# Decoder block with self-attention, cross-attention and two mixture-of-experts layers

A Trainium2 kernel in raw Bass, and a series of changes to it. Each change is traced through the code, then its result is given.

The kernel gives each engine its own instruction stream, and semaphores with counted thresholds order the streams. SP moves weights, head stacks and the output by DMA. PE writes the eight PSUM banks with scores, transposes, values and expert projections, while ACT takes exponentials, gelus and many PSUM copies. DVE reduces maxima and combines expert results, and Pool splits maxima and does small elementwise work on SBUF. Self-attention runs as a software pipeline over heads, with scores rotating through banks 0 to 5 and BANK_V and BANK_M holding values and transposes; the last expert layer runs the first two experts with their halves interleaved and the rest in a loop with two weight slots.

## The inputs

The reference program's inputs, by name, type and shape:

~~~text
x: float32 [8, 128, 128]
ctx_768: float32 [8, 120, 96]
L0_attn_W_qkv: float32 [768, 128]
L0_attn_W_proj: float32 [128, 256]
L0_attn_lambda_q1: float32 [8]
L0_attn_lambda_q2: float32 [8]
L0_attn_lambda_k1: float32 [8]
L0_attn_lambda_k2: float32 [8]
L0_xattn_Wq: float32 [128, 128]
L0_xattn_bq: float32 [128]
L0_xattn_Wk: float32 [96, 128]
L0_xattn_bk: float32 [128]
L0_xattn_Wv: float32 [96, 128]
L0_xattn_bv: float32 [128]
L0_ffn_router_w: float32 [128, 8]
L0_ffn_w1: float32 [8, 128, 512]
L0_ffn_w2: float32 [8, 512, 128]
L1_attn_Wqkv: float32 [16, 128, 24]
L1_attn_bqkv: float32 [16, 24]
L1_attn_Wout: float32 [128, 128]
L1_attn_bout: float32 [128]
L1_xattn_w_q: float32 [128, 1024]
L1_xattn_w_kv: float32 [96, 2048]
L1_xattn_w_out: float32 [1024, 128]
L1_xattn_b_out: float32 [128]
L1_ffn_router_w: float32 [128, 16]
L1_ffn_router_b: float32 [16]
L1_ffn_w1: float32 [16, 128, 256]
L1_ffn_b1: float32 [16, 256]
L1_ffn_w2: float32 [16, 256, 128]
L1_ffn_b2: float32 [16, 128]
~~~

## The kernel

This version passes the check below. Parts that the changes do not touch are left out, as marked.

~~~python
from contextlib import ExitStack
import numpy as np
import concourse.bass as bass
from concourse import mybir
F32 = mybir.dt.float32
BF16 = mybir.dt.bfloat16
F32R = mybir.dt.float32r
I32 = mybir.dt.int32
ALU = mybir.AluOpType
ACT = mybir.ActivationFunctionType
AX = mybir.AxisListType
P = 128
B = 8
T = B * P
HALF = T // 2
L = 120
CD = 96
NH = 16
HD = 8
XD = 64
PAIRS = NH // 2
E0 = 8
F0 = 512 // P
E1 = 16
TOPK = 4
F1 = 256 // P
PARTS = 3
QUAD = 32
PIECES = 2
HEAD_BITS = -4096
EPS = 1e-5
RING = 8
LOADS = 3
LEAD = (6, 4, 2, 5, 4)
AHEAD_KEYS = 6
FIRST_KEYS = 2
BIG = -1e30
BANK_M0, BANK_M1, BANK_S, BANK_T, BANK_O = 0, 1, 2, 4, 6
BANK_V, BANK_M = 6, 7
BANK_PART = (BANK_M0, BANK_M1, BANK_O, BANK_O + 1)
C_ID, C_TRI, C_COSQ, C_SINQ, C_COSK, C_SINK, C_CS, C_CT = (P * n for n in range(8))
C_IOTA = 8 * P
C_R8 = C_IOTA + T
C_R16 = C_R8 + B * E0
C_EOFF = C_R16 + B * E1
C_SLOT = C_EOFF + B * E0
C_ALL = C_SLOT + E0
C_PICK = C_ALL
C_HOST = C_PICK + 4 * P
def constant_table():
    t = np.zeros((P, C_HOST), np.float32)
    n = np.arange(P)
    t[:, C_ID:C_ID + P] = np.eye(P)
    t[:, C_TRI:C_TRI + P] = n[:, None] <= n[None, :]
    inv = (1.0 / np.float32(10000.0) ** (np.arange(0, 2 * HD, 2, dtype=np.float32) / np.float32(2 * HD)))
    angle = (n.astype(np.float32)[None, :] * inv.astype(np.float32)[:, None]).astype(np.float32)
    cos, sin = np.tile(np.cos(angle), (NH, 1)), np.tile(np.sin(angle), (NH, 1))
    scale = HD ** -0.5
    t[:, C_COSQ:C_COSQ + P], t[:, C_SINQ:C_SINQ + P] = cos * scale, sin * scale
    t[:, C_COSK:C_COSK + P], t[:, C_SINK:C_SINK + P] = cos, sin
    t[:, C_CS:C_CS + P] = np.where(n[None, :] > n[:, None], BIG, 0.0)
    t[:, C_CT:C_CT + P] = np.where(n[:, None] > n[None, :], BIG, 0.0)
    t[:, C_IOTA:C_IOTA + T] = np.arange(T)[None, :]
    t[:, C_R8:C_R8 + B * E0] = (np.arange(B * E0) % 8 != 0)[None, :]
    t[:, C_R16:C_R16 + B * E1] = (np.arange(B * E1) % E1 != 0)[None, :]
    t[:, C_EOFF:C_EOFF + B * E0] = (np.arange(B * E0) // B * P)[None, :]
# ... lines 67 to 72 left out
    def __init__(self, count):
        order = [("s", v, h) for v in range(2) for h in range(2)]
        for n in range(count):
            order += [("t", n, 0), ("t", n, 1)]
            if n + 2 < count:
                order += [("s", n + 2, 0), ("s", n + 2, 1)]
        self.order, self.at = order, {use: p for p, use in enumerate(order)}
    def first_bank(self, kind, v, h):
        return 2 * (self.at[kind, v, h] % 3)
    def earlier(self, kind, v, h):
        p = self.at[kind, v, h]
        return self.order[p - 3] if p >= 3 else None
class Chain:
    def __init__(self, eng, sem):
        self.eng, self.sem, self.n = eng, sem, 0
    def __call__(self, ins):
        ins.then_inc(self.sem, 1)
        self.n = self.n + 1
    def wait(self):
        self.eng.wait_ge(self.sem, self.n)
    def enter(self, i, first, stride):
        self.entered, self.stride = self.n, stride
        self.n = (i - first) * stride + self.entered
    def leave(self, times):
        self.n = self.entered + times * self.stride
def decoder_kernel(nc, d, out):
    with ExitStack() as ctx:
        def sb(name, shape, dt=F32):
            return ctx.enter_context(nc.sbuf_tensor(name, shape, dt))
        def sem(name):
            return ctx.enter_context(nc.semaphore(name))
        ps = ctx.enter_context(nc.psum_tensor("ps", [P, 8, 512], F32))
        con = sb("con", [P, C_ALL])
        identb, trib, onesb, causS, causT = (sb(n, [P, P], BF16) for n in ("identb", "trib", "onesb", "causS", "causT"))
        one = sb("one", [P, 1])
        xres = sb("xres", [P, B, P])
# ... lines 109 to 119 left out
        with nc.sbuf_tensor("late", [P, 2, 4, HALF], F32R) as late:
# ... lines 121 to 130 left out
        with nc.sbuf_tensor("near", [P, 2, 4, HALF], F32R) as near:
# ... lines 132 to 151 left out
        def area(at, *shape, dt=F32, rows=P):
            n = int(np.prod(shape)) * (2 if dt == BF16 else 4) // 4
            a = arena[0:rows, at:at + n]
            if dt == BF16:
                a = a.bitcast(BF16)
            names = "abcd"[:len(shape)]
            return a.rearrange(f"p ({' '.join(names)}) -> p {' '.join(names)}",
                               **dict(zip(names[1:], shape[1:]))) if len(shape) > 1 else a
# ... lines 160 to 178 left out
        def keys_E(n, half):
            cols = slice(half * 480, (half + 1) * 480)
            if n < 4:
                return kA[:, n, cols]
            if n < AHEAD_KEYS:
                at = 2 * (n - 4) + half
                return kB[:, at] if at < 3 else wqk0[:].rearrange("p a b -> p (a b)")[:, 0:480]
            return kE[:, n - AHEAD_KEYS, cols]
# ... lines 187 to 189 left out
        def vE(n):
            if n < 4:
                return area(9216 + n * T, B, P, rows=L)
            return before[0:L, (n - 4) * T:(n - 3) * T].rearrange("p (b n) -> p b n", b=B)
# ... lines 194 to 199 left out
        ROW = 4 * HALF
        KEYS = PIECES * P * ROW
        stacks = nc.dram_tensor("stacks", [2 * KEYS], F32, kind="Internal")
        ident = con[:, C_ID:C_ID + P]
        fill = onesb[:].unsqueeze(1).to_broadcast([P, 4, P])
        def bank(n, k=1):
            return ps[:, n, :] if k == 1 else ps[:, n:n + k, :].rearrange("p a b -> p (a b)")
        def tiles(ap, n, w):
            return ap[:, 0:n * w].rearrange("p (a b) -> p a b", b=w)
        maxima_bank = bank(BANK_M)[:, 0:P]
        def pair_of(turns, kind, v, h):
            first = turns.first_bank(kind, v, h)
            return ps[:, first:first + 2, :].rearrange("p a (t n) -> p (a t) n", n=P)
        def place(v, count):
            return v // (count // 2), v % (count // 2) // 2, v % 2
        def over(ap, n):
            return ap.unsqueeze(1).to_broadcast([ap.shape[0], n, ap.shape[1]])
        def half_of(ap, half):
            return ap[:, 4 * half:4 * half + 4, :]
        def early(n, k):
            return isinstance(n, int) and n < k
        def late_head(n, count):
            return isinstance(n, int) and n >= count
        def along(ap, n):
            return ap.unsqueeze(2).to_broadcast([ap.shape[0], ap.shape[1], n])
# ... lines 225 to 256 left out
        A, D = Heads("a", 0), Heads("d", NH // RING)
# ... lines 258 to 279 left out
        def _(sp):
            def load(dst, src, signal):
                sp.dma_start(dst, src).then_inc(signal, 16)
# ... lines 283 to 311 left out
            def heads(a, first, count, total):
                for v in range(first, first + count):
                    if v >= RING:
                        sp.wait_ge(a.st, 2 * (v - RING + 1))
                    load_stacks(a, v, total)
            def keep_queries(c, p):
                sp.dma_start(bass.AP(stacks, p * P * ROW + c * T, [[ROW, P], [1, T]]), rope[:, 2 * c + 1 - p, :]).then_inc(A.kept, 16)
            def keep_keys(c, p):
                sp.dma_start(bass.AP(stacks, KEYS + p * ROW + c * T, [[2 * ROW, P], [1, T]]), rope[:, 4 + 2 * c + 1 - p, :]
                             ).then_inc(A.kept, 16)
# ... lines 322 to 350 left out
            for p, (queries, keys) in enumerate(((D.hi, D.hi), (D.qlo, D.klo))):
                sp.wait_ge(queries, 1)
                sp.dma_start(bass.AP(stacks, p * P * ROW, [[T, P], [1, T]]), rope[:, 1 - p, :]).then_inc(D.kept, 16)
                sp.wait_ge(keys, 2 - p)
                sp.dma_start(bass.AP(stacks, KEYS + p * ROW, [[2 * ROW, PAIRS * HD], [T, 2], [1, T]]), rope[:, 3 - p, :]
                             ).then_inc(D.kept, 16)
            sp.wait_ge(D.kept, 16 * 4)
            heads(D, 0, PAIRS, PAIRS)
            def weights(pair, slot):
                sp.dma_start(wE[:, slot, :], d["wqE"][:, bass.ds(pair * P, P)]).then_inc(e_w[slot], 16)
            weights(0, 0)
            weights(1, 1)
            sp.wait_ge(D.y, 2)
            sp.dma_start(woE, d["woE"]).then_inc(e_wo, 16)
            with sp.Fori(0, PAIRS // 2 - 1) as i:
                pair = [sp.snap(i * 2 + (u + 2)) for u in range(2)]
                projected = [sp.snap(i * 4 + 2 * (u + 1)) for u in range(2)]
                for u in range(2):
                    sp.wait_ge(e_q, projected[u])
                    weights(pair[u], u)
            def up_weights(e, slot):
                sp.dma_start(w1s[:, slot, :], d["w1b"][bass.ds(e, 1), :, :]).then_inc(g_w1[slot], 16)
                sp.dma_start(b1s[:, slot, :], d["b1"][bass.ds(e, 1), :, :]).then_inc(g_w1[slot], 16)
            def down_weights(e, slot):
                sp.dma_start(w2s[:, slot, :, :], d["w2b"][bass.ds(e, 1), :, :, :]).then_inc(g_w2[slot], 16)
            for e in range(2):
                up_weights(e, e)
                down_weights(e, e)
            with sp.Fori(0, E1 // 2 - 1) as i:
                nxt = [sp.snap(i * 2 + (u + 2)) for u in range(2)]
                done = [sp.snap(i * 8 + 6 + 2 * u) for u in range(2)]
                used = [sp.snap(i * 4 + 2 * (u + 1)) for u in range(2)]
                for u in range(2):
                    sp.wait_ge(g_gelu, done[u])
                    up_weights(nxt[u], u)
                    sp.wait_ge(g_dn, used[u])
                    down_weights(nxt[u], u)
            for half in range(2):
                sp.wait_ge(ln_out, 2 * 5 + half + 1)
                sp.dma_start(out[:, 4 * half:4 * half + 4, :], xres[:, 4 * half:4 * half + 4, :]).then_inc(g_out, 16)
            sp.wait_ge(g_out, 32)
        @block.gpsimd
        def _(pool):
            for n, (tile, value) in enumerate((
                    (onesb[:], 1.0), (one[:], 1.0), (mhalf[:], -0.5), (vB[:, :, P:P + 1], 1.0), (vs[:], 0.0),
                    (vs[:, :, :, 16:17], 1.0))):
                nc.gpsimd.memset(tile, value).then_inc(fixed, 1)
                pool.wait_ge(fixed, n + 1)
            pch = Chain(pool, pchain)
            def sum_rotary(n, turn):
                pool.wait_ge(A.mul, turn)
                nc.gpsimd.tensor_tensor(rope[:, 2 * n, :], rope[:, 2 * n, :], rope[:, 2 * n + 1, :],
                                        ALU.subtract if n % 2 == 0 else ALU.add).then_inc(A.full, 1)
            def low_piece(a, n, turn):
                pool.wait_ge(a.hi, turn)
                nc.gpsimd.tensor_tensor(rope[:, 2 * n, :], rope[:, 2 * n, :], rope[:, 2 * n + 1, :], ALU.subtract
                                        ).then_inc(a.qlo, 1)
            def values(a, v, count):
                c, m, half = place(v, count)
                wide = 16 if a is A else 8
                at = 64 * m + (0 if a is A else 8 * c)
                tiles_of = vall[:, 4 * half:4 * half + 4, 64 * m:64 * m + 64].rearrange("p b (j d) -> p j b d", j=4)
                if a is D:
                    tiles_of = tiles_of[:, :, :, 8 * c:8 * c + 8]
                nc.gpsimd.tensor_copy(vs[:, v % 2, :, 0:wide].rearrange("p (j b) d -> p j b d", j=4), tiles_of).then_inc(a.vs, 1)
            def split_maxima(a, v):
                pool.wait_ge(a.mhi, v + 1)
                nc.gpsimd.tensor_tensor(mparts[:, v % 2, :, 16:32], over(negm[:, v % 2, :], 4), mparts[:, v % 2, :, 0:16],
                                        ALU.subtract).then_inc(a.msplit, 1)
            def add_outputs(v):
                c, m, half = place(v, NH)
                pool.wait_ge(A.div, v + 1)
                second = ot[:, half]
                pch(nc.gpsimd.tensor_tensor(second, second, along(lams[:, 5:6].to_broadcast([P, 16]), 16), ALU.mult))
                pch.wait()
                both = oall[:, 4 * half:4 * half + 4, 64 * m:64 * m + 64].rearrange("p b (j d) -> p j b d", j=4)
                nc.gpsimd.tensor_tensor(both, both, second.rearrange("p (j b) d -> p j b d", j=4), ALU.add).then_inc(A.norm, 1)
            def heads(a, count):
                pool.wait_ge(a.vall, 4 if a is A else 2)
                split_maxima(a, 0)
                split_maxima(a, 1)
                for n in range(count + 2):
# ... lines 433 to 436 left out
                    if n + 2 < count:
                        split_maxima(a, n + 2)
                    if a is A and n - 2 >= NH // 2:
                        add_outputs(n - 2)
            sum_rotary(0, 1)
# ... lines 442 to 446 left out
            def rsqrt(k, half):
                s = slice(4 * half, 4 * half + 4)
                pool.wait_ge(ln_var, 2 * k + half + 1)
                pch(nc.gpsimd.tensor_scalar(rstd[:, s], mv[:, s, 1], EPS, None, ALU.add))
                pch.wait()
                nc.gpsimd.tensor_tensor(rstd[:, s], rstd[:, s], mhalf[:, s], ALU.pow).then_inc(ln_rstd, 1)
            def add_bias(k, bias):
                pool.wait_ge(ln_xT, 2 * k)
                pool.wait_ge(ln_out, 2 * k)
                nc.gpsimd.tensor_tensor(xres[:], xres[:], over(bias[:], B), ALU.add).then_inc(resb, 1)
            heads(A, NH)
            rsqrt(0, 0)
# ... lines 459 to 475 left out
            def pair_norm(n, slot):
                for g in range(4):
                    pool.wait_ge(e_rz, n * 4 + g + 1)
                    weights = probs[:, slot, 4 * g:4 * g + 4, 0:L]
                    nc.gpsimd.tensor_tensor(weights, weights, along(rzE[:, slot, 4 * g:4 * g + 4], L), ALU.mult
                                            ).then_inc(e_norm, 1)
# ... lines 482 to 489 left out
        def _(pe):
            mm = nc.tensor.matmul
            def keep_busy(count, at):
                for _ in range(count):
                    mm(bank(at), onesb[:], fill, start=True, stop=True)
            def free_banks(a, kind, n):
                for h in range(2):
                    old = a.use.earlier(kind, n, h)
                    if old is not None:
                        pe.wait_ge(a.max if old[0] == "s" else a.exp, 2 * old[1] + old[2] + 1)
            def head_banks(a, kind, n, causal, mask):
                free_banks(a, kind, n)
                banks = [bank(a.use.first_bank(kind, n, j // 2) + j % 2) for j in range(4)]
                if causal:
                    for o in banks:
                        mm(tiles(o, 4, P), identb[:], over(mask[:], 4), start=True, stop=False)
                return banks
            def scores(a, n, causal):
                q, k = queries_of[n % RING], keys_of[n % RING]
                banks = head_banks(a, "s", n, causal, causS)
                for b in range(4):
                    cols = slice(b * P, (b + 1) * P)
                    for j in range(4):
                        rows = slice(QUAD * j, QUAD * j + QUAD)
                        last = mm(banks[j][:, cols], q[rows, cols], k[rows, cols], start=not causal, stop=not causal or b == 3)
                        if b == 3 and j % 2 == 1:
                            last.then_inc(a.s, 1)
            def scores_t(a, n, causal):
                q, k = queries_of[n % RING], keys_of[n % RING]
                banks = head_banks(a, "t", n, causal, causT)
                pe.wait_ge(a.mc, n + 1)
                for b in range(4):
                    cols = slice(b * P, (b + 1) * P)
                    for j in range(4):
                        rows = slice(QUAD * j, QUAD * j + QUAD)
                        mm(banks[j][:, cols], k[rows, cols], q[rows, cols], start=not causal, stop=False)
                    for j in range(4):
                        rows = slice(QUAD * j, QUAD * j + QUAD)
                        last = mm(banks[j][:, cols], pick[rows, b, :], mT[rows, n % 2, :], start=False, stop=not causal or b == 3)
                        if b == 3 and j % 2 == 1:
                            last.then_inc(a.st, 1)
            def head_maxima(a, n):
                pe.wait_ge(a.msplit, n + 1)
                if n >= 1:
                    pe.wait_ge(a.mc, n)
                if n >= 3:
                    pe.wait_ge(a.div, n - 2)
                nc.tensor.transpose(maxima_bank, mparts[:, n % 2].rearrange("p a b -> p (a b)"), ident).then_inc(a.mt, 1)
            def head_values(a, n, part):
                if part == 0:
                    pe.wait_ge(a.vs, n + 1)
                    if n >= 1:
                        pe.wait_ge(a.ot, n)
                pe.wait_ge(a.exp, 2 * n + part + 1)
                for t in range(8 * part, 8 * part + 8):
                    j, k = divmod(t, 4)
                    last = mm(bank(BANK_V)[32 * k:32 * k + 32, j * P:(j + 1) * P], vs[:, n % 2, t, :], probs[:, n % 2, t, :],
                              start=True, stop=True)
                if part == 1:
                    last.then_inc(a.pv, 1)
            def head_token(a, n, count):
                pe.wait_ge(a.ot, n + 1)
                pe.wait_ge(a.mc, min(n + 3, count))
                if a is A and n + 2 > FIRST_KEYS:
                    pe.wait_ge(ka_copied, min(n + 2 - FIRST_KEYS, 2 * AHEAD_KEYS))
                if n >= 1:
                    pe.wait_ge(a.div, n)
                for k in range(4):
                    last = nc.tensor.transpose(bank(BANK_M)[:, k * P:(k + 1) * P], outT[:, k * P:(k + 1) * P], ident)
                last.then_inc(a.to, 1)
            def keys_ahead(n, pair, half):
                if pair == 0 and half == 0:
                    pe.wait_ge(ld_d, 16 * 11)
                pe.wait_ge(A.mc, n + 2)
                pe.wait_ge(A.div, n - 1)
                mm(bank(BANK_M)[:, 0:480], wkA[:, pair * P:(pair + 1) * P], ctxT[:, half * 480:(half + 1) * 480],
                   start=True, stop=True).then_inc(ka_made, 1)
            def heads(a, count, causal):
                def loaded(n):
                    pe.wait_ge(a.stack[n % RING], (a.turns + n // RING + 1) * 16 * LOADS)
                for n in range(2):
                    loaded(n)
                    scores(a, n, causal)
                    keep_busy(LEAD[n], BANK_V)
                head_maxima(a, 0)
                keep_busy(LEAD[2], BANK_V)
                for n in range(count + 2):
                    if n < count:
                        scores_t(a, n, causal)
                    if n == 0:
                        keep_busy(LEAD[3], BANK_V)
                    if n >= 2:
                        head_token(a, n - 2, count)
                    if 0 <= n - 1 < count:
                        head_values(a, n - 1, 0)
                    if n + 2 < count:
                        loaded(n + 2)
                        scores(a, n + 2, causal)
                    if n + 1 < count:
                        head_maxima(a, n + 1)
                    if n == 0:
                        keep_busy(LEAD[4], BANK_V)
                    if 0 <= n - 1 < count:
                        head_values(a, n - 1, 1)
                    if a is A and 0 <= n - FIRST_KEYS < 2 * AHEAD_KEYS:
                        keys_ahead(n, *divmod(n - FIRST_KEYS, 2))
            def finish(a, chunks, w):
                keep_busy(5, BANK_T)
                pe.wait_ge(a.norm, PAIRS)
                per = 4 // chunks
                banks = (BANK_S, BANK_S + 1, BANK_T, BANK_T + 1)
                for g in range(B // per):
                    for k in range(per):
                        for c in range(chunks):
                            o = bank(banks[g])[:, (k * chunks + c) * P:(k * chunks + c + 1) * P]
                            last = nc.tensor.transpose(o, oall[:, g * per + k, c * P:(c + 1) * P], ident)
                    last.then_inc(a.post, 1)
                for half in range(2):
                    pe.wait_ge(a.postc, (half + 1) * B // per // 2)
                    for k in range(4):
                        b = 4 * half + k
                        for c in range(chunks):
                            last = mm(bank(BANK_O + half)[:, k * P:(k + 1) * P], oT[:, b, c, :],
                                      w[:, c, :] if chunks == 2 else w[:],
                                      start=c == 0, stop=c == chunks - 1)
                    last.then_inc(a.y, 1)
            def to_feature_half(k, half, first=BANK_M0):
                pe.wait_ge(ln_out, 2 * k + half + 1)
                for j in range(4):
                    last = nc.tensor.transpose(bank(first + half)[:, j * P:(j + 1) * P], xres[:, 4 * half + j, :], ident)
                last.then_inc(ln_tp, 1)
            def to_feature(k):
                for half in range(2):
                    to_feature_half(k, half)
            pe.wait_ge(fixed, 1)
            keep_busy(9, BANK_M0)
            pe.wait_ge(ld_a, 32)
            for t in range(4):
                for half in range(2):
                    if t == 0 and half == 1:
                        pe.wait_ge(ld_h, 16)
                    last = mm(bank(2 * t + half), wqk0[:, t, :], xT[:, half * HALF:(half + 1) * HALF],
                              start=True, stop=True)
                last.then_inc(A.qk, 1)
            pe.wait_ge(ld_b, 16)
            pe.wait_ge(A.mul, 2)
            for g in range(4):
                for k in range(2):
                    b = 2 * g + k
                    last = mm(bank(g)[:, k * 256:(k + 1) * 256], xT[:, b * P:(b + 1) * P], wv0[:], start=True, stop=True)
                last.then_inc(A.vps, 1)
            pe.wait_ge(ld_x, 16 * 7)
            pe.wait_ge(A.mul, 4)
            for half in range(2):
                mm(bank(4 + half)[:, 0:480], wkB[:], ctxT[:, half * 480:(half + 1) * 480],
                   start=True, stop=True).then_inc(bkv, 1)
            for half in range(2):
                for k in range(4):
                    b = 4 * half + k
                    last = mm(bank(6 + half)[0:L, k * P:(k + 1) * P], ctxT[:, b * L:(b + 1) * L], wvB[:],
                              start=True, stop=True)
                last.then_inc(bkv, 1)
            pe.wait_ge(A.vall, 4)
            keep_busy(4, BANK_M0)
            pe.wait_ge(bkvc, 4)
            pe.wait_ge(fixed, 6)
            pe.wait_ge(tables, 5)
            heads(A, NH, causal=False)
            finish(A, 2, wproj0)
            keep_busy(10, BANK_T)
            to_feature(0)
            for half in range(2):
                pe.wait_ge(ln_xT, half + 1)
                mm(bank(BANK_S + half), wqB[:], xT[:, half * HALF:(half + 1) * HALF], start=True, stop=True).then_inc(b_q, 1)
            kb = before[:, 0:960]
            for half in range(2):
# ... lines 666 to 693 left out
            mm(bank(BANK_S + 1)[:, 0:B * E0], trib[:], smb[:, 0, :], start=True, stop=False)
            mm(bank(BANK_S + 1)[:, 0:B * E0], onesb[:], smb[:, 1, :], start=False, stop=True).then_inc(f_cnt, 1)
            pe.wait_ge(f_slot, 1)
            keep_busy(5, BANK_M0)
# ... lines 698 to 752 left out
            def project_late_keys(k):
                if k > 0:
                    pe.wait_ge(e_kc, 2 * k)
                for half in range(2):
                    mm(bank(BANK_T + half)[:, 0:480], wkL[:, k * P:(k + 1) * P], ctxT[:, half * 480:(half + 1) * 480],
                       start=True, stop=True).then_inc(e_k, 1)
            pe.wait_ge(f_r, 2)
            for t in range(2):
# ... lines 761 to 778 left out
            def project_queries(n, slot):
                for half in range(2):
                    if n >= 2:
                        pe.wait_ge(e_oc, 2 * (n - 2) + half + 1)
                    mm(bank(BANK_O + half), wE[:, slot, :], xT[:, half * HALF:(half + 1) * HALF],
                       start=True, stop=True).then_inc(e_q, 1)
            def pair_scores(n, slot, half):
                first = (BANK_S, BANK_M0)[half]
# ... lines 787 to 807 left out
            def pair_values(n, slot):
                for half in range(2):
                    pe.wait_ge(e_ptc, n * 4 + 2 * half + 2)
                    if n >= 1:
                        pe.wait_ge(e_oc, n * 2 + half - 1)
                    for b in range(4 * half, 4 * half + 4):
                        for j in range(2):
                            last = mm(bank(BANK_O + half)[64 * j:64 * j + 64, b % 4 * P:(b % 4 + 1) * P],
                                      vE(n)[:, b, 64 * j:64 * j + 64], ptE[:, slot, 8 * half + 4 * j + b % 4, :], start=True, stop=True)
                    last.then_inc(e_pv, 1)
            def pair_step(n, slot, turn, last=False):
                if not last:
                    pe.wait_ge(e_w[1 - slot], (turn + slot) * 16)
                    project_queries(n + 1, 1 - slot)
# ... lines 822 to 829 left out
            for n in range(AHEAD_KEYS, PAIRS):
                project_values(n, (BANK_S, BANK_T)[n - AHEAD_KEYS])
            keep_busy(3, BANK_M0)
            to_feature_half(3, 0)
            keep_busy(2, BANK_M0 + 1)
            to_feature_half(3, 1)
            pe.wait_ge(ln_xT, 8)
# ... lines 837 to 842 left out
            def project_out(at, half, blocks, pairs):
                for k in blocks:
                    b = 4 * half + k
                    for p in pairs:
                        last = mm(bank(at)[:, k * P:(k + 1) * P], otall[:, p, b * P:(b + 1) * P], woE[:, p, :],
                                  start=p == pairs[0], stop=p == pairs[-1])
                return last
            OLDER, NEWER = range(0, PAIRS - 2), range(PAIRS - 2, PAIRS)
            for n in range(PAIRS - 1):
                pair_step(n, n % 2, n // 2 + 1)
            pe.wait_ge(e_wo, 16)
            pe.wait_ge(e_oc, 2 * (PAIRS - 2))
            pe.wait_ge(e_sub, 4 * PAIRS - 1)
            project_out(BANK_M0, 0, (0, 1), OLDER)
            pair_weights(PAIRS - 1, 1, 0)
            pair_weights(PAIRS - 1, 1, 1)
            project_out(BANK_M0, 0, (2,), OLDER)
            pair_weights(PAIRS - 1, 1, 2)
            pair_weights(PAIRS - 1, 1, 3)
            project_out(BANK_M0, 0, (3,), OLDER).then_inc(e_y, 1)
            pair_values(PAIRS - 1, 1)
            pe.wait_ge(e_sub, 4 * PAIRS)
            pe.wait_ge(e_oc, 2 * PAIRS - 1)
            project_out(BANK_S, 0, range(4), NEWER).then_inc(e_y, 1)
            pe.wait_ge(e_oc, 2 * PAIRS)
            project_out(BANK_M1, 1, (0, 1, 2), range(PAIRS))
            to_feature_half(4, 0, BANK_O)
            project_out(BANK_M1, 1, (3,), range(PAIRS)).then_inc(e_y, 1)
            def up_half(e, slot, turn, half):
                pe.wait_ge(g_w1[slot], turn * 32)
                for f in range(F1):
                    u = F1 * half + f
                    if early(e, 2) and e == 1:
                        pe.wait_ge(g_gelu, F1 * 2 * half + f + 1)
                    elif not early(e, 1):
                        pe.wait_ge(g_gelu, e * 4 + u - 3)
                    mm(bank(BANK_S + u), w1s[:, slot, f * P:(f + 1) * P], xT[:, half * HALF:(half + 1) * HALF],
                       start=True, stop=True).then_inc(g_up, 1)
            def up(e, slot, turn):
                for half in range(2):
                    up_half(e, slot, turn, half)
            def down(e, slot, turn, first=False):
                banks = (BANK_M0, BANK_O)[slot]
                pe.wait_ge(g_w2[slot], turn * 16)
                for half in range(2):
                    pe.wait_ge(g_gelu, e * 4 + 2 * half + 2 if not early(e, 1) or half == 0 else 6)
                    if not first:
                        pe.wait_ge(g_acc, e * 2 + half - 1)
                    for k in range(4):
                        b = 4 * half + k
                        for f in range(F1):
                            last = mm(bank(banks + half)[:, k * P:(k + 1) * P], hid1[:, slot, f, b * P:(b + 1) * P],
                                      w2s[:, slot, f, :], start=f == 0, stop=f == F1 - 1)
                    last.then_inc(g_dn, 1)
            pe.wait_ge(ln_xT, 8 + 1)
            up_half(0, 0, 1, 0)
            up_half(1, 1, 1, 0)
            keep_busy(4, BANK_T)
            to_feature_half(4, 1, BANK_O)
            pe.wait_ge(ln_xT, 8 + 2)
            up_half(0, 0, 1, 1)
            for b in range(B):
                last = mm(bank(BANK_O)[:, b * E1:(b + 1) * E1], xT[:, b * P:(b + 1) * P], rw1[:], start=True, stop=True)
            last.then_inc(g_log, 1)
            down(0, 0, 1, first=True)
            up_half(1, 1, 1, 1)
            pe.wait_ge(g_c, 1)
# ... lines 910 to 917 left out
            for half in range(2):
                for k in range(4):
                    b = 4 * half + k
                    last = mm(bank(BANK_O + half)[:, k * P:(k + 1) * P], oT[0:E1, b, 0, :], b2s[:], start=True, stop=True)
                last.then_inc(g_b2, 1)
            pe.wait_ge(g_acc, 2)
            down(1, 1, 1, first=True)
            with pe.Fori(1, E1 // 2 - 1) as i:
                for u in range(2):
# ... lines 927 to 932 left out
        def _(act):
            ach = Chain(act, achain)
            def fn(o, i, f, **kw):
                return nc.scalar.activation(o, i, f, **kw)
            def heads(a, count):
                def exponentials(n, h):
                    act.wait_ge(a.st, 2 * n + h + 1)
                    if h == 0 and n >= 2:
                        act.wait_ge(a.pv, n - 1)
                    fn(probs[:, n % 2, 8 * h:8 * h + 8, :], pair_of(a.use, "t", n, h), ACT.Exp).then_inc(a.exp, 1)
                def copy_maxima(n):
                    act.wait_ge(a.mt, n + 1)
                    fn(mT[:, n % 2, :], maxima_bank, ACT.Copy).then_inc(a.mc, 1)
                def copy_outputs(n):
                    act.wait_ge(a.pv, n + 1)
                    if n >= 1:
                        act.wait_ge(a.to, n)
                    fn(outT[:], bank(BANK_V), ACT.Copy).then_inc(a.ot, 1)
                copy_maxima(0)
                for n in range(count + 1):
# ... lines 953 to 966 left out
            def finish(a, chunks):
                per = 4 // chunks
                banks = (BANK_S, BANK_S + 1, BANK_T, BANK_T + 1)
                for g in range(B // per):
                    act.wait_ge(a.post, g + 1)
                    o = oT[:, g * per:(g + 1) * per, 0:chunks, :]
                    fn(o, bank(banks[g]).rearrange("p (a b c) -> p a b c", b=chunks, c=P), ACT.Copy).then_inc(a.postc, 1)
            def feature_copy(k, half, first=BANK_M0):
                act.wait_ge(ln_tp, 2 * k + half + 1)
                fn(xT[:, half * HALF:(half + 1) * HALF], bank(first + half), ACT.Copy).then_inc(ln_xT, 1)
            def feature_copies(k):
                for half in range(2):
                    feature_copy(k, half)
            def table_of(f):
                ach(fn(lams[:, 7:8], one[:], f))
                ach.wait()
# ... lines 983 to 985 left out
            def values(g):
                act.wait_ge(A.vps, g + 1)
                fn(vall[:, 2 * g:2 * g + 2, :], bank(g).rearrange("p (a b) -> p a b", a=2), ACT.Copy).then_inc(A.vall, 1)
# ... lines 989 to 998 left out
            for half in range(2):
                act.wait_ge(bkv, 2 + half + 1)
                fn(vB[0:L, 4 * half:4 * half + 4, 0:P], tiles(bank(6 + half)[0:L, :], 4, P), ACT.Copy).then_inc(bkvc, 1)
            heads(A, NH)
            finish(A, 2)
# ... lines 1004 to 1008 left out
            for half in range(2):
                act.wait_ge(b_pt, half + 1)
                fn(probs[0:L, 1, 4 * half:4 * half + 4, :], tiles(bank(BANK_S + half)[0:L, :], 4, P), ACT.Copy).then_inc(b_ptc, 1)
            for half in range(2):
                act.wait_ge(ln_out, 2 + half + 1)
# ... lines 1014 to 1027 left out
            def hi_part(q):
                act.wait_ge(f_dn, 2 * q + 2)
                fn(epart[:, 0, 2 * q:2 * q + 2, :], tiles(bank(BANK_PART[q]), 2, P), ACT.Copy).then_inc(f_ehi, 1)
            def mid_part(q):
                act.wait_ge(f_erest, q + 1)
                fn(epart[:, 1, 2 * q:2 * q + 2, :], eout[:, 2 * q:2 * q + 2, :], ACT.Copy).then_inc(f_emid, 1)
# ... lines 1034 to 1047 left out
            def copy_values(n, first):
                for half in range(2):
                    act.wait_ge(e_v, n * 2 + half + 1)
                    fn(vE(n)[:, 4 * half:4 * half + 4, :], tiles(bank(first + half)[0:L, :], 4, P),
                       ACT.Copy).then_inc(e_vc, 1)
# ... lines 1053 to 1056 left out
            def copy_queries(n, slot):
                for half in range(2):
                    act.wait_ge(e_q, n * 2 + half + 1)
                    if n >= 2:
                        act.wait_ge(e_s, 4 * (n - 2) + 2 * half + 2)
                    fn(qE[:, slot, 4 * half:4 * half + 4, :], tiles(bank(BANK_O + half), 4, P),
                       ACT.Copy, scale=XD ** -0.5).then_inc(e_qa, 1)
            def copy_late_keys(k):
                for half in range(2):
                    act.wait_ge(e_k, 2 * k + half + 1)
                    fn(keys_E(AHEAD_KEYS + k, half), bank(BANK_T + half)[:, 0:480], ACT.Copy).then_inc(e_kc, 1)
            def pair_exps(n, slot, g):
                act.wait_ge(e_sub, n * 4 + g + 1)
                tile = probs[:, slot, 4 * g:4 * g + 4, 0:L]
                fn(tile, tile, ACT.Exp).then_inc(e_exp, 1)
            def pair_weights(n, slot, g):
                act.wait_ge(e_pt, n * 4 + g + 1)
                if g == 0 and not early(n, 2):
                    act.wait_ge(e_pv, 2 * (n - 1))
                fn(ptE[:, slot, 4 * g:4 * g + 4, :], tiles(bank(BANK_T + g % 2)[0:L, :], 4, P), ACT.Copy).then_inc(e_ptc, 1)
            def pair_outputs(n, half):
                act.wait_ge(e_pv, n * 2 + half + 1)
                fn(otall[:, n, half * HALF:(half + 1) * HALF], bank(BANK_O + half), ACT.Copy).then_inc(e_oc, 1)
# ... lines 1080 to 1108 left out
            def gelus(e, slot, halves=(0, 1), made=None):
                for half in halves:
                    for f in range(F1):
                        u = F1 * half + f
                        act.wait_ge(g_up, e * 4 + u + 1 if made is None else made + f + 1)
                        if u == 0 and made is None:
                            act.wait_ge(g_dn, e * 2 - 2)
                        fn(hid1[:, slot, f, half * HALF:(half + 1) * HALF], bank(BANK_S + u), ACT.Gelu,
                           bias=b1s[:, slot, f:f + 1]).then_inc(g_gelu, 1)
            feature_copy(4, 0, BANK_O)
            for e in range(2):
# ... lines 1120 to 1126 left out
            for half in range(2):
                act.wait_ge(g_ct, half + 1)
                fn(oT[0:E1, 4 * half:4 * half + 4, 0, :], tiles(bank(BANK_O + half)[0:E1, :], 4, P), ACT.Copy).then_inc(g_ctc, 1)
            with act.Fori(1, E1 // 2) as i:
                for u in range(2):
# ... lines 1132 to 1134 left out
        def _(dve):
            dch = Chain(dve, dchain)
            tt, ts, stt = nc.vector.tensor_tensor, nc.vector.tensor_scalar, nc.vector.scalar_tensor_tensor
            def link(ins):
                dch(ins)
                dch.wait()
            def heads(a, count, finish_head):
                def maxima(n, h):
                    dve.wait_ge(a.s, 2 * n + h + 1)
                    if h == 0 and n >= 2:
                        dve.wait_ge(a.msplit, n - 1)
                    nc.vector.tensor_reduce(negm[:, n % 2, 8 * h:8 * h + 8], pair_of(a.use, "s", n, h), AX.X, ALU.max,
                                            negate=True).then_inc(a.max, 1)
                def high_maxima(n):
                    dve.wait_ge(a.max, 2 * n + 2)
                    if n >= 2:
                        dve.wait_ge(a.mt, n - 1)
                    ts(mparts[:, n % 2, :, 0:16].bitcast(I32), over(negm[:, n % 2, :], 4).bitcast(I32), HEAD_BITS, None,
                       ALU.bitwise_and).then_inc(a.mhi, 1)
# ... lines 1154 to 1181 left out
            def high_piece(a, n):
                return ts(rope[:, 2 * n + 1, :].bitcast(I32), rope[:, 2 * n, :].bitcast(I32), HEAD_BITS, None, ALU.bitwise_and
                          ).then_inc(a.hi, 1)
            def low_keys(a, n, turn):
                dve.wait_ge(a.hi, turn)
                tt(rope[:, 2 * n, :], rope[:, 2 * n, :], rope[:, 2 * n + 1, :], ALU.subtract).then_inc(a.klo, 1)
# ... lines 1188 to 1214 left out
            def rotate(n):
                dve.wait_ge(A.qk, 2 if n < 2 else 4)
                rotary(n, 0 if n < 2 else 4, *((C_COSQ, C_SINQ) if n < 2 else (C_COSK, C_SINK)))
# ... lines 1218 to 1278 left out
            def by_token(n):
                return sm[:, n, 0:B * E0].rearrange("p (b e) -> p b e", e=E0)
            def by_expert(ap):
                return ap.rearrange("p (e b) -> p b e", b=B)
# ... lines 1283 to 1311 left out
            for q in range(E0 // 2):
                two = slice(2 * q, 2 * q + 2)
                dve.wait_ge(f_ehi, q + 1)
                tt(eout[:, two, :], tiles(bank(BANK_PART[q]), 2, P), epart[:, 0, two, :], ALU.subtract).then_inc(f_erest, 1)
                dve.wait_ge(f_emid, q + 1)
                tt(epart[:, 2, two, :], eout[:, two, :], epart[:, 1, two, :], ALU.subtract).then_inc(f_epart, 1)
# ... lines 1318 to 1338 left out
            for half in range(2):
                dve.wait_ge(D.vps, half + 1)
                tt(vall[:, 4 * half:4 * half + 4, 0:P], tiles(bank(6 + half), 4, P), over(bvD[:], 4), ALU.add).then_inc(D.vall, 1)
            heads(D, PAIRS, finish_d)
            dve.wait_ge(resb, 2)
# ... lines 1344 to 1389 left out
            def b16(n):
                return sm[:, n, :].rearrange("p (b e) -> p b e", e=E1)
# ... lines 1392 to 1412 left out
            for half in range(2):
                dve.wait_ge(g_b2, half + 1)
                tt(half_of(racc, half), tiles(bank(BANK_O + half), 4, P), half_of(xres, half), ALU.add).then_inc(g_acc, 1)
            def accumulate(e, slot, half):
                banks = (BANK_M0, BANK_O)[slot]
# ... lines 1418 to 1444 left out
def kernel(**inputs):
# ... lines 1446 to 1451 left out
    def pair_order(w):
        n = w.shape[1]
        return w.reshape(PAIRS, 2, n, HD).transpose(2, 0, 3, 1).reshape(n, P)
# ... lines 1455 to 1483 left out
    for name, v in arrays.items():
        v = np.ascontiguousarray(v)
        feed[f"in_{name}"] = v
        d[name] = nc.dram_tensor(f"in_{name}", v.shape, mybir.dt.from_np(v.dtype), kind="ExternalInput").ap()
    out = nc.dram_tensor("out", (P, B, P), F32, kind="ExternalOutput").ap()
# ... lines 1489 to 1492 left out
~~~

## The check

Each version is built for the chip and then run in the instruction-level simulator with its race detector on. The run must end, and the outputs must be finite and agree with the reference within bounds. A version can fail by a data race (a PSUM bank conflict among them), a semaphore race, a deadlock, NaN or inf, wrong values, a read of memory that it has not written, or a refusal by the build. The simulator fills memory that was never written with NaN and refuses most reads of bytes that still belong to an earlier tile.

## Change 1, to the kernel above

~~~diff
--- before.py
+++ after.py
@@ -872,9 +872,7 @@
                 pe.wait_ge(g_w1[slot], turn * 32)
                 for f in range(F1):
                     u = F1 * half + f
-                    if early(e, 2) and e == 1:
-                        pe.wait_ge(g_gelu, F1 * 2 * half + f + 1)
-                    elif not early(e, 1):
+                    if not early(e, 1):
                         pe.wait_ge(g_gelu, e * 4 + u - 3)
                     mm(bank(BANK_S + u), w1s[:, slot, f * P:(f + 1) * P], xT[:, half * HALF:(half + 1) * HALF],
                        start=True, stop=True).then_inc(g_up, 1)
~~~

The change drops the separate g_gelu thresholds that up_half used for expert 1, so that expert now takes the general wait of e * 4 + u - 3. Two things are to be checked: whether expert 0's second-half gelus have read BANK_S + 2 and BANK_S + 3 before up_half(1, 1, 1, 1) overwrites them, and whether up_half(1, 1, 1, 0) still follows the first-half reads of BANK_S and BANK_S + 1.

F1 is 2. For expert 0, `down` reads the first half of hid1 behind g_gelu >= 2 and the second half behind g_gelu >= 6. A gelu reads its PSUM bank and writes hid1 in one instruction, so at 6 expert 0's reads of BANK_S + 2 and BANK_S + 3 are over. With e = 1 and u = 2, 3, `e * 4 + u - 3` gives only 3 and 4. On PE, though, `down(0, 0, 1, first=True)` stands directly before `up_half(1, 1, 1, 1)`, and its half-1 wait stops the PE stream until g_gelu is 6. The second-half reads therefore precede the overwrite.

In `up_half(1, 1, 1, 0)` u is 0 and 1, so the general form gives 1 and 2; the dropped `F1 * 2 * half + f + 1` gave 1 and 2 as well. `gelus` takes f in ascending order, so count 1 frees BANK_S and count 2 frees BANK_S + 1.

Expert 0 still skips the wait through `early(e, 1)`, and loop experts, which are not Python ints, already took the general branch.

Verdict: it passes the check.

Result: the version passed the check.

## Change 2, to the kernel above

This one passes the check and is taken as given; later changes start from it.

~~~diff
--- before.py
+++ after.py
@@ -33,7 +33,8 @@
 LOADS = 3
 LEAD = (6, 4, 2, 5, 4)
 AHEAD_KEYS = 6
-FIRST_KEYS = 2
+FIRST_KEYS = 3
+DENSE = (4, 3) + (2,) * 12 + (2, 2)
 BIG = -1e30
 BANK_M0, BANK_M1, BANK_S, BANK_T, BANK_O = 0, 1, 2, 4, 6
 BANK_V, BANK_M = 6, 7
@@ -540,6 +541,8 @@
                     pe.wait_ge(a.vs, n + 1)
                     if n >= 1:
                         pe.wait_ge(a.ot, n)
+                    if a is A:
+                        keep_busy(DENSE[n], BANK_V)
                 pe.wait_ge(a.exp, 2 * n + part + 1)
                 for t in range(8 * part, 8 * part + 8):
                     j, k = divmod(t, 4)
~~~

## Change 3, on top of change 2

~~~diff
--- before.py
+++ after.py
@@ -379,7 +379,7 @@
                 down_weights(e, e)
             with sp.Fori(0, E1 // 2 - 1) as i:
                 nxt = [sp.snap(i * 2 + (u + 2)) for u in range(2)]
-                done = [sp.snap(i * 8 + 6 + 2 * u) for u in range(2)]
+                done = [sp.snap(i * 8 + 4 * (u + 1)) for u in range(2)]
                 used = [sp.snap(i * 4 + 2 * (u + 1)) for u in range(2)]
                 for u in range(2):
                     sp.wait_ge(g_gelu, done[u])
@@ -541,8 +541,6 @@
                     pe.wait_ge(a.vs, n + 1)
                     if n >= 1:
                         pe.wait_ge(a.ot, n)
-                    if a is A:
-                        keep_busy(DENSE[n], BANK_V)
                 pe.wait_ge(a.exp, 2 * n + part + 1)
                 for t in range(8 * part, 8 * part + 8):
                     j, k = divmod(t, 4)
@@ -594,6 +592,10 @@
                         keep_busy(LEAD[4], BANK_V)
                     if 0 <= n - 1 < count:
                         head_values(a, n - 1, 1)
+                    if a is A and n == 1:
+                        pe.wait_ge(a.mc, 3)
+                        for _ in range(3):
+                            mm(tiles(bank(BANK_M), 4, P)[:, 1:4, :], onesb[:], over(onesb[:], 3), start=True, stop=True)
                     if a is A and 0 <= n - FIRST_KEYS < 2 * AHEAD_KEYS:
                         keys_ahead(n, *divmod(n - FIRST_KEYS, 2))
             def finish(a, chunks, w):
~~~

The change removes the DENSE fillers, adds three matmuls into the last three quarters of BANK_M at n == 1, and lowers SP's first g_gelu threshold per pass. Two things are to be checked: whether g_gelu at done[0] implies, in every pass, that slot 0 of w1s and b1s is fully read, and whether BANK_M holds nothing unread once a.mc reaches 3.

In pass 0 `done[0]` is 4, after which `up_weights(nxt[u], u)` loads expert 2 over slot 0 of w1s and b1s. PE issues `up_half(0, 0, 1, 0)` and `up_half(1, 1, 1, 0)`, two matmuls each, then passes `pe.wait_ge(ln_xT, 8 + 2)` before `up_half(0, 0, 1, 1)`. The thresholds `F1 * 2 * half + f + 1`, 5 and 6 at half 1, and the 6 in `down` place expert 0's second-half gelus fifth and sixth. Count 4 thus covers only first halves and can arrive before `up_half(0, 0, 1, 1)` reads w1s slot 0. That read waits for g_w1[0] >= 32, met by the first load, so nothing orders it against the second load. Later passes hold: expert 2i ends at 8i + 4.

The b1s slot is exposed too, but its gelus follow those matmuls through g_up, so w1s is met first.

In BANK_M, a.mc >= 3 means `copy_maxima(2)` is finished; `head_token` begins at n == 2 and `keys_ahead` at n == 3, so nothing there is unread. The weight load races with the PE read.

Verdict: it fails with a data race.

Result: the version failed with a data race.

~~~text
RaceCondition: Single-core race (core 0)
READ(w1a) without proper synchronization with prior op WRITE(w1a) that updates g_w1_0 to 48, but this READ only waited on g_w1_0 >= 32. The prior op is SDMA packets on HWDGE queue of SP (qSPDynamicHW) engines 0,1,2,3,4,5,6,7,8,9,10,11,12,13,14,15 (#135 on engine 0).
Prior Instruction I-257 :  SP DMACopy out=[dt.float32@w1a_set+2048:[[4096, 128], [1, 256]], R64[SP_bcreg0_lo:SP_bcreg0_hi]] in=[dt.float32@in_w1b_set:R[SP_tmp_255][[256, 128], [1, 256]], R64[SP_bcreg0_lo:SP_bcreg0_hi]] queue=qSPDynamicHW mode=Copy oob_is_err=True cce_op=AluOpType.bypass single_packet=False ant_dge_precooked=True  update:S[g_w1_0]+=16
[cut]
~~~

## Change 4, on top of change 2

~~~diff
--- before.py
+++ after.py
@@ -594,6 +594,10 @@
                         keep_busy(LEAD[4], BANK_V)
                     if 0 <= n - 1 < count:
                         head_values(a, n - 1, 1)
+                    if a is A and n == 1:
+                        pe.wait_ge(a.mc, 3)
+                        for _ in range(3):
+                            mm(tiles(bank(BANK_M), 4, P)[:, 1:4, :], onesb[:], over(onesb[:], 3), start=True, stop=True)
                     if a is A and 0 <= n - FIRST_KEYS < 2 * AHEAD_KEYS:
                         keys_ahead(n, *divmod(n - FIRST_KEYS, 2))
             def finish(a, chunks, w):
@@ -875,9 +879,7 @@
                 pe.wait_ge(g_w1[slot], turn * 32)
                 for f in range(F1):
                     u = F1 * half + f
-                    if early(e, 2) and e == 1:
-                        pe.wait_ge(g_gelu, F1 * 2 * half + f + 1)
-                    elif not early(e, 1):
+                    if not early(e, 1):
                         pe.wait_ge(g_gelu, e * 4 + u - 3)
                     mm(bank(BANK_S + u), w1s[:, slot, f * P:(f + 1) * P], xT[:, half * HALF:(half + 1) * HALF],
                        start=True, stop=True).then_inc(g_up, 1)
~~~

The change adds three filler matmuls into BANK_M at n == 1 behind a wait on a.mc, and gives expert 1 in up_half the general g_gelu threshold. Two things are to be checked: whether a.mc can reach 3 without later PE work, and whether expert 0's second-half gelus have read BANK_S + 2 and BANK_S + 3 before up_half(1, 1, 1, 1) writes them.

The third increment of a.mc comes from `copy_maxima(2)`, which waits for a.mt >= 3; `head_maxima(a, 2)` supplies that earlier in step n == 1. FIRST_KEYS is 3, so after the new wait and fillers PE goes to `scores_t(a, 2)`. With causal=False `head_banks` issues no matmul, and `pe.wait_ge(a.mc, n + 1)` there already asks for 3. The version it starts from issues no PE work between these two points, so ACT needs none of it. At 3 the read of maxima_bank is over, and neither `head_token` nor `keys_ahead` has yet written BANK_M.

For expert 1, u = 2 and 3 give thresholds 3 and 4 in `up_half(1, 1, 1, 1)`. The preceding PE call, `down(0, 0, 1, first=True)`, waits for g_gelu >= 6 before it reads the second half of hid1 slot 0. The gelus that wrote that half read BANK_S + 2 and BANK_S + 3 in the same instructions, so both banks are free. At u = 0 and 1 the thresholds stay 1 and 2.

Verdict: it passes the check.

Result: the version passed the check.
